# Per-batch expert adapter: down projection, GELU, up projection, residual, layer norm

A Trainium2 kernel in raw Bass, and a series of changes to it. Each change is traced through the code, then its result is given.

The kernel handles four batches, each with the weights of one of the experts, chosen by an index that SP loads at run time. SP, and ScalarE for the first piece of `x`, load inputs into `x_raw`, `w_raw` and `ln_gb`, which have one slot per batch. ScalarE, GpSimd and VectorE split most operands into a rounded `F32R` part and a remainder in two-slot buffers, and TensorE sums the products in `hid_ps` and then in `y_ps`, where the transposed residual is placed first. ScalarE applies the GELU with its bias, VectorE computes the layer norm with GpSimd supplying `rstd`, and SP stores the two-slot `result`; in the last batch ScalarE and GpSimd finish tile 1. All order between engines and transfers comes from explicit semaphores.

## The reference

~~~python
import numpy as np
import jax
import jax.numpy as jnp
def _softmax(x, axis=-1):
    return jax.nn.softmax(x, axis=axis)
def _gelu(x):
    return jax.nn.gelu(x, approximate=True)
def _silu(x):
    return jax.nn.silu(x)
def _sigmoid(x):
    return jax.nn.sigmoid(x)
def _layernorm(x, axis=-1, eps=1e-05):
    m = jnp.mean(x, axis=axis, keepdims=True)
    v = jnp.var(x, axis=axis, keepdims=True)
    return (x - m) / jnp.sqrt(v + eps)
def _scatter_add(tgt, idx, src, axis=0):
    return tgt.at[idx].add(src)
def _segment_sum(src, seg, n):
    return jax.ops.segment_sum(src, seg, n)
kernel_name = 'mk_cond_seq_d1_seqx_r4_b5667f'
def setup_inputs(seed: int=0):
    np.random.seed(seed)
    _w = jnp.asarray
    def _rec_inputs():
        import jax
        import jax.numpy as jnp
        _rk = jax.random.key(seed)
        x = -1.528e-05 + 0.9999 * jax.random.normal(jax.random.fold_in(_rk, 1), (4, 512, 512), jnp.float32)
        _lenS = 512 - jax.random.randint(jax.random.fold_in(_rk, 7), (4,), 0, max(1, 512 // 4) + 1, jnp.int32)
        _lenS2 = 512 - jax.random.randint(jax.random.fold_in(_rk, 8), (4,), 0, max(1, 512 // 4) + 1, jnp.int32)
        itok_B_1_2 = jax.random.randint(jax.random.fold_in(_rk, 11), (4,), 1, 3, jnp.int32)
        return (x, itok_B_1_2)
    x, itok_B_1_2 = _rec_inputs()
    def _L0_cond_setup():
        import jax, jax.numpy as jnp
        import numpy as np
        B, S, H = (8, 512, 512)
        BN = 256
        E = 3
        LN_EPS = 1e-05
        key = jax.random.key(seed)
        ks = jax.random.split(key, 8)
        stream = jax.random.randint(ks[0], (B,), 0, E, dtype=jnp.int32)
        hidden_states = jax.random.normal(ks[1], (B, S, H), dtype=jnp.float32)
        W_down = jax.random.normal(ks[2], (E, H, BN), dtype=jnp.float32) * 0.02
        b_down = jnp.zeros((E, BN), dtype=jnp.float32)
        W_up = jax.random.normal(ks[3], (E, BN, H), dtype=jnp.float32) * 0.02
        b_up = jnp.zeros((E, H), dtype=jnp.float32)
        ln_w = jnp.ones((E, H), dtype=jnp.float32)
        ln_b = jnp.zeros((E, H), dtype=jnp.float32)
        return {'stream': stream, 'hidden_states': hidden_states, 'W_down': W_down, 'b_down': b_down, 'W_up': W_up, 'b_up': b_up, 'ln_w': ln_w, 'ln_b': ln_b}
    _L0_cond_all = _L0_cond_setup()
    _L0_cond_in = {k: v for k, v in _L0_cond_all.items() if k in ('W_down', 'b_down', 'W_up', 'b_up', 'ln_w', 'ln_b')}
    del _L0_cond_all
    return {'x': x, 'itok_B_1_2': itok_B_1_2, 'L0_cond_W_down': _L0_cond_in['W_down'], 'L0_cond_b_down': _L0_cond_in['b_down'], 'L0_cond_W_up': _L0_cond_in['W_up'], 'L0_cond_b_up': _L0_cond_in['b_up'], 'L0_cond_ln_w': _L0_cond_in['ln_w'], 'L0_cond_ln_b': _L0_cond_in['ln_b']}
def reference(x, itok_B_1_2, L0_cond_W_down, L0_cond_b_down, L0_cond_W_up, L0_cond_b_up, L0_cond_ln_w, L0_cond_ln_b):
    import jax
    import jax.numpy as jnp
    def _L0_cond_ref(stream, hidden_states, W_down, b_down, W_up, b_up, ln_w, ln_b):
        import jax, jax.numpy as jnp
        import numpy as np
        B, S, H = (8, 512, 512)
        BN = 256
        E = 3
        LN_EPS = 1e-05
        Wd = W_down[stream]
        bd = b_down[stream]
        Wu = W_up[stream]
        bu = b_up[stream]
        g = ln_w[stream]
        b = ln_b[stream]
        residual = hidden_states
        h = jnp.einsum('bsh,bhk->bsk', hidden_states, Wd) + bd[:, None, :]
        h = jax.nn.gelu(h, approximate=False)
        h = jnp.einsum('bsk,bkh->bsh', h, Wu) + bu[:, None, :]
        h = residual + h
        mean = jnp.mean(h, axis=-1, keepdims=True)
        var = jnp.mean(jnp.square(h - mean), axis=-1, keepdims=True)
        h = (h - mean) * jax.lax.rsqrt(var + LN_EPS)
        return h * g[:, None, :] + b[:, None, :]
    x = _L0_cond_ref(itok_B_1_2, x, L0_cond_W_down, L0_cond_b_down, L0_cond_W_up, L0_cond_b_up, L0_cond_ln_w, L0_cond_ln_b)
    return x
_drawn_inputs = setup_inputs
def setup_inputs(seed=0):
    import zlib
    import numpy as np
    out = dict(_drawn_inputs(seed))
    spreads = {'L0_cond_b_down': (0.0, 0.416),
     'L0_cond_b_up': (0.0, 0.1),
     'L0_cond_ln_w': (1.0, 0.2),
     'L0_cond_ln_b': (0.0, 0.1)}
    factors = {}
    for name, (base, spread) in spreads.items():
        noise = np.random.default_rng([zlib.crc32(name.encode()), seed]).standard_normal(out[name].shape)
        drawn = base * np.exp(spread * noise) if base else spread * noise
        out[name] = jnp.asarray(drawn.astype(out[name].dtype))
    for name, factor in factors.items():
        out[name] = (out[name] * factor).astype(out[name].dtype)
    return out
~~~

## The kernel

This version passes the check below.

~~~python
from contextlib import ExitStack
import concourse.bass as bass
from concourse import mybir
F32 = mybir.dt.float32
F32R = mybir.dt.float32r
ACT = mybir.ActivationFunctionType
ALU = mybir.AluOpType
P = 128
WARM_UP_PRODUCTS = 12
EPS = 1e-5
DMA = 16
BIAS_PAD = 64
def conditional_adapter_kernel(
    nc: bass.Bass,
    x_cols: bass.AP,
    expert_of_batch: bass.AP,
    weights: bass.AP,
    ln_rows: bass.AP,
    out: bass.AP,
):
    B, _, KT, S = x_cols.shape
    H = KT * P
    BN = (weights.shape[2] - BIAS_PAD) // (2 * KT * P) * P
    JT = BN // P
    TT = S // P
    HALF = KT // 2
    BIAS0 = KT * BN
    WD_END = BIAS0 + 8
    WU0 = BIAS0 + BIAS_PAD
    WROW = WU0 + JT * H
    assert WROW == weights.shape[2] and JT + KT <= 8
    assert (B, KT, JT, TT) == (4, 4, 2, 4) and H <= 512 and S <= 512
    out_rows = out.rearrange("b (p t) h -> b p t h", t=TT)
    LAST = B - 1
    with ExitStack() as ctx:
        def sb(name, shape, dt=F32):
            return ctx.enter_context(nc.sbuf_tensor(name, shape, dt, align_bytes=64))
        def sem(name):
            return ctx.enter_context(nc.semaphore(name))
        x_raw = sb("x_raw", [P, B, KT, S])
        w_raw = sb("w_raw", [P, B, WROW])
        ln_gb = sb("ln_gb", [P, B, 2, H])
        x_res = sb("x_res", [P, 2, KT, S])
        x_hi = sb("x_hi", [P, 2, KT, S], F32R)
        x_lo = sb("x_lo", [P, 2, KT, S], F32R)
        wd_hi = sb("wd_hi", [P, 2, KT, BN], F32R)
        wd_lo = sb("wd_lo", [P, 2, KT, BN], F32R)
        wu_hi = sb("wu_hi", [P, 2, JT, H], F32R)
        wu_lo = sb("wu_lo", [P, 2, JT, H], F32R)
        hid_hi = sb("hid_hi", [P, 2, JT, S], F32R)
        hid_lo = sb("hid_lo", [P, 2, JT, S], F32R)
        result = sb("result", [P, 2, TT, H])
        stats = sb("stats", [P, 2, TT, 6])
        mean_var = sb("mean_var", [P, 2, TT, 2])
        var_eps = sb("var_eps", [P, 2, TT])
        rstd = sb("rstd", [P, 2, TT])
        minus_half = sb("minus_half", [P, TT])
        ident = sb("ident", [P, P])
        hid_ps = ctx.enter_context(nc.psum_tensor("hid_ps", [P, 2, JT, S], F32))
        y_ps = ctx.enter_context(nc.psum_tensor("y_ps", [P, TT, H], F32))
        def raw_wd(b, k0, k1):
            return w_raw[:, b, k0 * BN:k1 * BN].rearrange("q (k n) -> q k n", n=BN)
        def raw_wu(b, j0, j1):
            return w_raw[:, b, WU0 + j0 * H:WU0 + j1 * H].rearrange("q (j n) -> q j n", n=H)
        def bias_down(b, j):
            return w_raw[:, b, BIAS0 + j:BIAS0 + j + 1]
        def bias_up(b, k):
            return w_raw[:, b, BIAS0 + JT + k:BIAS0 + JT + k + 1]
        x_in = [[sem(f"x_in{b}{c}") for c in range(2)] for b in range(B)]
        first_wd_in = [sem(f"first_wd_in{c}") for c in range(2)]
        wd_in = [first_wd_in[1]] + [sem(f"wd_in{b}") for b in range(1, B)]
        wu_in = [sem(f"wu_in{b}") for b in range(B)]
        ln_in = [sem(f"ln_in{b}") for b in range(B)]
        stored = [[sem(f"stored{b}{c}") for c in range(2)] for b in range(LAST)]
        stored_last = [sem(f"stored_last{t}") for t in range(TT)]
        ident_zero = sem("ident_zero")
        ident_done = sem("ident_done")
        half_done = sem("half_done")
        first_wd_lo_done = sem("first_wd_lo_done")
        wd_lo_done = sem("wd_lo_done")
        wu_lo_done = sem("wu_lo_done")
        x_lo_done = sem("x_lo_done")
        rstd_done = sem("rstd_done")
        shifted = sem("shifted")
        first_wd_hi_done = sem("first_wd_hi_done")
        wd_hi_done = sem("wd_hi_done")
        wu_hi_done = sem("wu_hi_done")
        x_hi_done = sem("x_hi_done")
        x_res_done = sem("x_res_done")
        hid_hi_done = sem("hid_hi_done")
        hid_done = sem("hid_done")
        scaled = sem("scaled")
        early_x_hi_done = sem("early_x_hi_done")
        early_x_lo_done = sem("early_x_lo_done")
        hid_lo_done = sem("hid_lo_done")
        stats_done = sem("stats_done")
        mean_done = sem("mean_done")
        var_done = sem("var_done")
        centred = sem("centred")
        norm_done = sem("norm_done")
        last_norm_done = sem("last_norm_done")
        hid_ps_done = sem("hid_ps_done")
        res_placed = sem("res_placed")
        y_done = sem("y_done")
        EARLY = KT + HALF
        def psum_of_half(half):
            return LAST % 2 if half == 0 else 1 - LAST % 2
        def half_tokens(half):
            return slice(half * S // 2, (half + 1) * S // 2)
        SHARED_T = 1
        LAST_ON_DVE = [t for t in range(TT) if t != SHARED_T]
        block = ctx.enter_context(nc.Block())
        @block.sync
        def _(sp):
            expert = [sp.value_load(expert_of_batch[0:1, 0:1], min_val=0, max_val=weights.shape[0] - 1)]
            def row_of(b):
                return weights[bass.ds(expert[b], 1), :, :].rearrange("e q n -> (e q) n")
            def load_x(b, c):
                ks = slice(HALF * c, HALF * (c + 1))
                sp.dma_start(x_raw[:, b, ks, :], x_cols[b, :, ks, :]).then_inc(x_in[b][c], DMA)
            def load_wd(b):
                sp.dma_start(w_raw[:, b, 0:WD_END], row_of(b)[:, 0:WD_END]).then_inc(wd_in[b], DMA)
            def load_wu(b):
                sp.dma_start(w_raw[:, b, WU0:WROW], row_of(b)[:, WU0:WROW]).then_inc(wu_in[b], DMA)
            def load_ln(b):
                sp.dma_start(ln_gb[:, b, :, :].rearrange("q a h -> q (a h)"),
                             ln_rows[bass.ds(expert[b], 1), :].to_broadcast([P, 2 * H])).then_inc(ln_in[b], DMA)
            def store(b):
                for c in range(2):
                    ts = slice(2 * c, 2 * c + 2)
                    sp.wait_ge(norm_done, TT * b + 2 * c + 2)
                    sp.dma_start(out_rows[b, :, ts, :], result[:, b % 2, ts, :]).then_inc(stored[b][c], DMA)
            sp.dma_start(w_raw[:, 0, 0:HALF * BN], row_of(0)[:, 0:HALF * BN]).then_inc(first_wd_in[0], DMA)
            sp.dma_start(w_raw[:, 0, HALF * BN:WD_END], row_of(0)[:, HALF * BN:WD_END]).then_inc(first_wd_in[1], DMA)
            load_x(0, 1)
            load_wu(0)
            load_x(1, 0)
            load_x(1, 1)
            _, others = nc.values_load_multi_w_load_instructions(
                expert_of_batch[0:1, 1:B], engines=(mybir.EngineType.SP,), min_val=0, max_val=weights.shape[0] - 1)
            expert.extend(others)
            for b in range(1, B):
                if b > 1:
                    load_x(b, 0)
                    load_x(b, 1)
                load_wd(b)
                load_wu(b)
                load_ln(b - 1)
            load_ln(LAST)
            for b in range(LAST):
                store(b)
            for t in range(TT):
                if t == SHARED_T:
                    sp.wait_ge(shifted, 1)
                else:
                    sp.wait_ge(last_norm_done, LAST_ON_DVE.index(t) + 1)
                sp.dma_start(out_rows[LAST, :, t, :], result[:, LAST % 2, t, :]).then_inc(stored_last[t], DMA)
            for b in range(LAST):
                for c in range(2):
                    sp.wait_ge(stored[b][c], DMA)
            for t in range(TT):
                sp.wait_ge(stored_last[t], DMA)
        @block.gpsimd
        def _(pool):
            def lo_x(b, k):
                pool.wait_ge(x_hi_done, 2 * (b - 1) + k // HALF)
                nc.gpsimd.tensor_tensor(x_lo[:, b % 2, k, :], x_raw[:, b, k, :], x_hi[:, b % 2, k, :].bitcast(F32),
                                        ALU.subtract).then_inc(x_lo_done, 1)
            def lo_wd(b, c):
                pool.wait_ge(wd_hi_done, b)
                p, k0, k1 = b % 2, HALF * c, HALF * (c + 1)
                nc.gpsimd.tensor_tensor(wd_lo[:, p, k0:k1, :], raw_wd(b, k0, k1), wd_hi[:, p, k0:k1, :].bitcast(F32),
                                        ALU.subtract).then_inc(wd_lo_done, 1)
            def lo_wu(b, j):
                pool.wait_ge(wu_hi_done, b + 1)
                nc.gpsimd.tensor_tensor(wu_lo[:, b % 2, j, :], raw_wu(b, j, j + 1)[:, 0, :],
                                        wu_hi[:, b % 2, j, :].bitcast(F32), ALU.subtract).then_inc(wu_lo_done, 1)
            def inverse_std(b, t0, t1):
                pool.wait_ge(var_done, TT * b + t1)
                nc.gpsimd.tensor_tensor(rstd[:, b % 2, t0:t1], var_eps[:, b % 2, t0:t1], minus_half[:, t0:t1],
                                        ALU.pow).then_inc(rstd_done, t1 - t0)
            nc.gpsimd.memset(ident[:], 0.0).then_inc(ident_zero, 1)
            nc.gpsimd.memset(minus_half[:], -0.5).then_inc(half_done, 1)
            pool.wait_ge(ident_zero, 1)
            nc.gpsimd.affine_select(out=ident[:], in_=ident[:], compare_op=ALU.not_equal, fill=1.0, base=0,
                                    pattern=[[-1, P]], channel_multiplier=1).then_inc(ident_done, 1)
            pool.wait_ge(half_done, 1)
            pool.wait_ge(first_wd_hi_done, 1)
            nc.gpsimd.tensor_tensor(wd_lo[:, 0, :, P:BN], raw_wd(0, 0, KT)[:, :, P:BN],
                                    wd_hi[:, 0, :, P:BN].bitcast(F32), ALU.subtract).then_inc(first_wd_lo_done, 1)
            for b in range(B):
                for j in range(JT):
                    lo_wu(b, j)
                if b < LAST:
                    if b:
                        lo_x(b + 1, 0)
                        lo_x(b + 1, 1)
                    if b:
                        lo_wd(b + 1, 0)
                    lo_x(b + 1, 2)
                    lo_x(b + 1, 3)
                    if not b:
                        lo_wd(b + 1, 0)
                    lo_wd(b + 1, 1)
                    inverse_std(b, 0, 2)
                    inverse_std(b, 2, TT)
            for t in range(3):
                inverse_std(LAST, t, t + 1)
            pool.wait_ge(scaled, 1)
            nc.gpsimd.tensor_tensor(result[:, LAST % 2, SHARED_T, :], result[:, LAST % 2, SHARED_T, :],
                                    ln_gb[:, LAST, 1, :], ALU.add).then_inc(shifted, 1)
            inverse_std(LAST, 3, TT)
        @block.scalar
        def _(act):
            def hi_x(b, c):
                p, ks = b % 2, slice(HALF * c, HALF * (c + 1))
                act.wait_ge(x_in[b][c], DMA)
                if b >= 2 and c == 0:
                    act.wait_ge(hid_ps_done, JT * (b - 1))
                nc.scalar.activation(x_hi[:, p, ks, :], x_raw[:, b, ks, :], ACT.Copy).then_inc(x_hi_done, 1)
            def hi_wd(b):
                act.wait_ge(wd_in[b], DMA)
                nc.scalar.activation(wd_hi[:, b % 2, :, :], raw_wd(b, 0, KT), ACT.Copy).then_inc(wd_hi_done, 1)
            def hi_wu(b):
                act.wait_ge(wu_in[b], DMA)
                if b >= 2:
                    act.wait_ge(y_done, TT * (b - 1))
                nc.scalar.activation(wu_hi[:, b % 2, :, :], raw_wu(b, 0, JT), ACT.Copy).then_inc(wu_hi_done, 1)
            def residual(b):
                act.wait_ge(wd_in[b], DMA)
                if b >= 2:
                    act.wait_ge(res_placed, TT * (b - 1))
                for k in range(KT):
                    act.wait_ge(x_in[b][k // HALF], DMA)
                    nc.scalar.activation(x_res[:, b % 2, k, :], x_raw[:, b, k, :], ACT.Identity,
                                         bias=bias_up(b, k)).then_inc(x_res_done, 1)
            def gelu(b, j):
                p = b % 2
                act.wait_ge(hid_ps_done, JT * b + j + 1)
                nc.scalar.activation(hid_hi[:, p, j, :], hid_ps[:, p, j, :], ACT.Gelu,
                                     bias=bias_down(b, j)).then_inc(hid_hi_done, 1)
                nc.scalar.activation(hid_ps[:, p, j, :], hid_ps[:, p, j, :], ACT.Gelu,
                                     bias=bias_down(b, j)).then_inc(hid_done, 1)
            def gelu_half(half, j):
                p, q, tokens = LAST % 2, psum_of_half(half), half_tokens(half)
                act.wait_ge(hid_ps_done, JT * (LAST + half) + j + 1)
                nc.scalar.activation(hid_hi[:, p, j, tokens], hid_ps[:, q, j, 0:S // 2], ACT.Gelu,
                                     bias=bias_down(LAST, j)).then_inc(hid_hi_done, 1)
                nc.scalar.activation(hid_ps[:, q, j, 0:S // 2], hid_ps[:, q, j, 0:S // 2], ACT.Gelu,
                                     bias=bias_down(LAST, j)).then_inc(hid_done, 1)
            act.dma_start(x_raw[:, 0, 0:HALF, :], x_cols[0, :, 0:HALF, :]).then_inc(x_in[0][0], DMA)
            nc.scalar.preload_act_table(ACT.Gelu)
            for c in range(2):
                act.wait_ge(first_wd_in[c], DMA)
            nc.scalar.activation(wd_hi[:, 0, :, P:BN], raw_wd(0, 0, KT)[:, :, P:BN],
                                 ACT.Copy).then_inc(first_wd_hi_done, 1)
            residual(0)
            gelu(0, 0)
            hi_wu(0)
            gelu(0, 1)
            hi_x(1, 1)
            hi_wd(1)
            for b in range(1, B):
                hi_wu(b)
                residual(b)
                if b < LAST:
                    hi_x(b + 1, 0)
                    hi_wd(b + 1)
                    gelu(b, 0)
                    gelu(b, 1)
                    hi_x(b + 1, 1)
            for half in range(2):
                for j in range(JT):
                    gelu_half(half, j)
            act.wait_ge(rstd_done, TT * LAST + SHARED_T + 1)
            act.wait_ge(centred, TT * LAST + SHARED_T + 1)
            nc.scalar.activation(result[:, LAST % 2, SHARED_T, :], y_ps[:, SHARED_T, :], ACT.Copy,
                                 scale=rstd[:, LAST % 2, SHARED_T:SHARED_T + 1]).then_inc(scaled, 1)
        @block.vector
        def _(dve):
            def split_x(b, k):
                p, n = b % 2, KT * b + k + 1
                dve.wait_ge(x_in[b][k // HALF], DMA)
                nc.vector.tensor_copy(x_hi[:, p, k, :], x_raw[:, b, k, :]).then_inc(early_x_hi_done, 1)
                dve.wait_ge(early_x_hi_done, n)
                nc.vector.tensor_tensor(x_lo[:, p, k, :], x_raw[:, b, k, :], x_hi[:, p, k, :].bitcast(F32),
                                        ALU.subtract).then_inc(early_x_lo_done, 1)
            def lo_hidden(b, j):
                p = b % 2
                dve.wait_ge(hid_done, JT * b + j + 1)
                nc.vector.tensor_tensor(hid_lo[:, p, j, :], hid_ps[:, p, j, :], hid_hi[:, p, j, :].bitcast(F32),
                                        ALU.subtract).then_inc(hid_lo_done, 1)
            def lo_hidden_half(half, j):
                p, q, tokens = LAST % 2, psum_of_half(half), half_tokens(half)
                dve.wait_ge(hid_done, JT * (LAST + half) + j + 1)
                nc.vector.tensor_tensor(hid_lo[:, p, j, tokens], hid_ps[:, q, j, 0:S // 2],
                                        hid_hi[:, p, j, tokens].bitcast(F32), ALU.subtract).then_inc(hid_lo_done, 1)
            def tile_stats(b, t):
                dve.wait_ge(y_done, TT * b + t + 1)
                nc.vector.bn_stats(stats[:, b % 2, t, :], y_ps[:, t, :]).then_inc(stats_done, 1)
            def moments(b, t):
                dve.wait_ge(stats_done, TT * b + t + 1)
                nc.vector.bn_aggr(mean_var[:, b % 2, t, :], stats[:, b % 2, t, :]).then_inc(mean_done, 1)
            def shift_var(b, t0, t1):
                dve.wait_ge(mean_done, TT * b + t1)
                nc.vector.tensor_scalar(var_eps[:, b % 2, t0:t1], mean_var[:, b % 2, t0:t1, 1], EPS, None,
                                        ALU.add).then_inc(var_done, t1 - t0)
            def centre(b, t):
                p = b % 2
                dve.wait_ge(mean_done, TT * b + t + 1)
                if t == 0:
                    dve.wait_ge(ln_in[b], DMA)
                nc.vector.scalar_tensor_tensor(out=y_ps[:, t, :], in0=y_ps[:, t, :], scalar=mean_var[:, p, t, 0:1],
                                               in1=ln_gb[:, b, 0, :], op0=ALU.subtract,
                                               op1=ALU.mult).then_inc(centred, 1)
            def finish(b, t):
                p, n = b % 2, TT * b + t + 1
                dve.wait_ge(rstd_done, n)
                dve.wait_ge(centred, n)
                if b >= 2:
                    dve.wait_ge(stored[b - 2][t // 2], DMA)
                nc.vector.scalar_tensor_tensor(out=result[:, p, t, :], in0=y_ps[:, t, :], scalar=rstd[:, p, t:t + 1],
                                               in1=ln_gb[:, b, 1, :], op0=ALU.mult, op1=ALU.add).then_inc(
                                                   last_norm_done if b == LAST else norm_done, 1)
            for k in range(KT):
                split_x(0, k)
            split_x(1, 0)
            for j in range(JT):
                lo_hidden(0, j)
            split_x(1, 1)
            for b in range(LAST):
                for t in range(0, TT, 2):
                    tile_stats(b, t)
                    tile_stats(b, t + 1)
                    moments(b, t)
                    moments(b, t + 1)
                    shift_var(b, t, t + 2)
                    centre(b, t)
                    centre(b, t + 1)
                if b + 1 < LAST:
                    finish(b, 0)
                    finish(b, 1)
                    lo_hidden(b + 1, 0)
                    finish(b, 2)
                    finish(b, 3)
                    lo_hidden(b + 1, 1)
                else:
                    finish(b, 0)
                    lo_hidden_half(0, 0)
                    finish(b, 1)
                    lo_hidden_half(0, 1)
                    finish(b, 2)
                    lo_hidden_half(1, 0)
                    finish(b, 3)
            for t in range(TT):
                tile_stats(LAST, t)
                moments(LAST, t)
                shift_var(LAST, t, t + 1)
                centre(LAST, t)
                if t in LAST_ON_DVE:
                    finish(LAST, t)
                if t == 0:
                    lo_hidden_half(1, 1)
        @block.tensor
        def _(pe):
            def warm_up():
                pe.wait_ge(ident_done, 1)
                for _ in range(WARM_UP_PRODUCTS):
                    nc.tensor.matmul(y_ps[:, 0, 0:P], ident[:], ident[:], start=True, stop=True)
            def down_whole(j):
                for k in range(KT):
                    if k % HALF == 0:
                        pe.wait_ge(x_in[0][k // HALF], DMA)
                        pe.wait_ge(first_wd_in[k // HALF], DMA)
                    last = nc.tensor.matmul(hid_ps[:, 0, j, :], raw_wd(0, k, k + 1)[:, 0, j * P:(j + 1) * P],
                                            x_raw[:, 0, k, :], start=(k == 0), stop=(k == KT - 1))
                last.then_inc(hid_ps_done, 1)
            def x_hi_ready(b, k):
                if KT * b + k < EARLY:
                    pe.wait_ge(early_x_hi_done, KT * b + k + 1)
                else:
                    pe.wait_ge(x_hi_done, 2 * (b - 1) + k // HALF)
            def x_lo_ready(b, k):
                if KT * b + k < EARLY:
                    pe.wait_ge(early_x_lo_done, KT * b + k + 1)
                else:
                    pe.wait_ge(x_lo_done, KT * (b - 1) + k + 1 - HALF)
            def wd_hi_ready(b):
                if b == 0:
                    pe.wait_ge(first_wd_hi_done, 1)
                else:
                    pe.wait_ge(wd_hi_done, b)
            def wd_lo_ready(b, k):
                if b == 0:
                    pe.wait_ge(first_wd_lo_done, 1)
                else:
                    pe.wait_ge(wd_lo_done, 2 * (b - 1) + k // HALF + 1)
            def down(b, j, first):
                p = b % 2
                cols = slice(j * P, (j + 1) * P)
                for k in range(KT):
                    if first:
                        wd_hi_ready(b)
                        x_hi_ready(b, k)
                    nc.tensor.matmul(hid_ps[:, p, j, :], wd_hi[:, p, k, cols], x_hi[:, p, k, :],
                                     start=(k == 0), stop=False)
                    if first:
                        x_lo_ready(b, k)
                    nc.tensor.matmul(hid_ps[:, p, j, :], wd_hi[:, p, k, cols], x_lo[:, p, k, :],
                                     start=False, stop=False)
                    if first:
                        wd_lo_ready(b, k)
                    last = nc.tensor.matmul(hid_ps[:, p, j, :], wd_lo[:, p, k, cols], x_hi[:, p, k, :],
                                            start=False, stop=(k == KT - 1))
                last.then_inc(hid_ps_done, 1)
            def down_half(half, j):
                b, p, q = LAST, LAST % 2, psum_of_half(half)
                cols = slice(j * P, (j + 1) * P)
                tokens = half_tokens(half)
                for k in range(KT):
                    if (half, j) == (0, 0):
                        wd_hi_ready(b)
                        x_hi_ready(b, k)
                    nc.tensor.matmul(hid_ps[:, q, j, 0:S // 2], wd_hi[:, p, k, cols], x_hi[:, p, k, tokens],
                                     start=(k == 0), stop=False)
                    if (half, j) == (0, 0):
                        x_lo_ready(b, k)
                    nc.tensor.matmul(hid_ps[:, q, j, 0:S // 2], wd_hi[:, p, k, cols], x_lo[:, p, k, tokens],
                                     start=False, stop=False)
                    if (half, j) == (0, 0):
                        wd_lo_ready(b, k)
                    last = nc.tensor.matmul(hid_ps[:, q, j, 0:S // 2], wd_lo[:, p, k, cols], x_hi[:, p, k, tokens],
                                            start=False, stop=(k == KT - 1))
                last.then_inc(hid_ps_done, 1)
            def place_residual(b, t):
                pe.wait_ge(x_res_done, KT * (b + 1))
                if b:
                    pe.wait_ge(norm_done, TT * (b - 1) + t + 1)
                for k in range(KT):
                    last = nc.tensor.matmul(y_ps[:, t, k * P:(k + 1) * P], x_res[:, b % 2, k, t * P:(t + 1) * P],
                                            ident[:], start=(k == 0), stop=False, is_transpose=True,
                                            skip_group_check=True)
                last.then_inc(res_placed, 1)
            def up(b, t, j):
                p = b % 2
                rows = slice(t * P, (t + 1) * P)
                n = JT * b + j + 1
                if b == LAST and t >= 2:
                    n += JT
                if t == 0 or (t == 2 and b == LAST):
                    pe.wait_ge(hid_hi_done, n)
                    pe.wait_ge(wu_hi_done, b + 1)
                    pe.wait_ge(wu_lo_done, JT * b + j + 1)
                nc.tensor.matmul(y_ps[:, t, :], hid_hi[:, p, j, rows], wu_hi[:, p, j, :],
                                 start=False, stop=False, skip_group_check=True)
                nc.tensor.matmul(y_ps[:, t, :], hid_hi[:, p, j, rows], wu_lo[:, p, j, :],
                                 start=False, stop=False, skip_group_check=True)
                if t == 0 or (t == 2 and b == LAST):
                    pe.wait_ge(hid_lo_done, n)
                last = nc.tensor.matmul(y_ps[:, t, :], hid_lo[:, p, j, rows], wu_hi[:, p, j, :],
                                        start=False, stop=(j == JT - 1), skip_group_check=True)
                if j == JT - 1:
                    last.then_inc(y_done, 1)
            warm_up()
            for b in range(LAST):
                if b == 0:
                    down_whole(0)
                else:
                    down(b, 0, True)
                down(b, 1, b == 0)
                for t in range(TT if b == 0 else 2):
                    place_residual(b, t)
                for t, j in [(0, 0), (1, 0), (0, 1), (1, 1)]:
                    up(b, t, j)
                for t in range(2, TT):
                    if b:
                        place_residual(b, t)
                    for j in range(JT):
                        up(b, t, j)
            down_half(0, 0)
            down_half(0, 1)
            down_half(1, 0)
            place_residual(LAST, 0)
            place_residual(LAST, 1)
            up(LAST, 0, 0)
            up(LAST, 0, 1)
            down_half(1, 1)
            up(LAST, 1, 0)
            up(LAST, 1, 1)
            for t in range(2, TT):
                place_residual(LAST, t)
                for j in range(JT):
                    up(LAST, t, j)
def kernel(x, itok_B_1_2, L0_cond_W_down, L0_cond_b_down, L0_cond_W_up, L0_cond_b_up, L0_cond_ln_w, L0_cond_ln_b):
    import numpy as np
    import concourse.bacc as bacc
    from concourse.bass_utils import run_bass_kernel_spmd
    x = np.asarray(x)
    B, S, H = x.shape
    E, _, BN = L0_cond_W_down.shape
    kt, jt, tt = H // P, BN // P, S // P
    by_partition = lambda a, n: np.asarray(a).reshape(E, n, P, -1).transpose(0, 2, 1, 3).reshape(E, P, -1)
    biases = np.concatenate([by_partition(L0_cond_b_down, jt), by_partition(L0_cond_b_up, kt)], axis=2)
    arrays = {
        "x_cols": np.ascontiguousarray(x.reshape(B, P, tt, kt, P).transpose(0, 4, 3, 2, 1).reshape(B, P, kt, S)),
        "expert_of_batch": np.ascontiguousarray(np.asarray(itok_B_1_2).reshape(1, B)),
        "weights": np.concatenate([by_partition(L0_cond_W_down, kt),
                                   np.pad(biases, ((0, 0), (0, 0), (0, BIAS_PAD - jt - kt))),
                                   by_partition(L0_cond_W_up, jt)], axis=2),
        "ln_rows": np.concatenate([np.asarray(L0_cond_ln_w), np.asarray(L0_cond_ln_b)], axis=1),
    }
    nc = bacc.Bacc("TRN2", target_bir_lowering=False, num_devices=1)
    ins = [nc.dram_tensor(name, a.shape, mybir.dt.from_np(a.dtype), kind="ExternalInput").ap()
           for name, a in arrays.items()]
    out = nc.dram_tensor("out", (B, S, H), F32, kind="ExternalOutput").ap()
    conditional_adapter_kernel(nc, *ins, out)
    r = run_bass_kernel_spmd(nc, [arrays], core_ids=[0])
    return r.results[0]["out"]
~~~

## The check

Each version is built for the chip and then run in the instruction-level simulator with its race detector on. The run must end, and the outputs must be finite and agree with the reference within bounds. A version can fail by a data race (a PSUM bank conflict among them), a semaphore race, a deadlock, NaN or inf, wrong values, a read of memory that it has not written, or a refusal by the build. The simulator fills memory that was never written with NaN and refuses most reads of bytes that still belong to an earlier tile.

## Change 1, to the kernel above

~~~diff
--- before.py
+++ after.py
@@ -18,12 +18,12 @@
     ln_rows: bass.AP,
     out: bass.AP,
 ):
-    B, _, KT, S = x_cols.shape
+    B, _, _, HALF, S = x_cols.shape
+    KT = 2 * HALF
     H = KT * P
     BN = (weights.shape[2] - BIAS_PAD) // (2 * KT * P) * P
     JT = BN // P
     TT = S // P
-    HALF = KT // 2
     BIAS0 = KT * BN
     WD_END = BIAS0 + 8
     WU0 = BIAS0 + BIAS_PAD
@@ -108,7 +108,10 @@
         def half_tokens(half):
             return slice(half * S // 2, (half + 1) * S // 2)
         SHARED_T = 1
-        LAST_ON_DVE = [t for t in range(TT) if t != SHARED_T]
+        SPLIT_T = 2
+        DVE_COLS = slice(0, H // 2)
+        ACT_COLS = slice(H // 2, H)
+        LAST_ON_DVE = [0, 2, 3]
         block = ctx.enter_context(nc.Block())
         @block.sync
         def _(sp):
@@ -117,7 +120,7 @@
                 return weights[bass.ds(expert[b], 1), :, :].rearrange("e q n -> (e q) n")
             def load_x(b, c):
                 ks = slice(HALF * c, HALF * (c + 1))
-                sp.dma_start(x_raw[:, b, ks, :], x_cols[b, :, ks, :]).then_inc(x_in[b][c], DMA)
+                sp.dma_start(x_raw[:, b, ks, :], x_cols[b, c]).then_inc(x_in[b][c], DMA)
             def load_wd(b):
                 sp.dma_start(w_raw[:, b, 0:WD_END], row_of(b)[:, 0:WD_END]).then_inc(wd_in[b], DMA)
             def load_wu(b):
@@ -132,7 +135,6 @@
                     sp.dma_start(out_rows[b, :, ts, :], result[:, b % 2, ts, :]).then_inc(stored[b][c], DMA)
             sp.dma_start(w_raw[:, 0, 0:HALF * BN], row_of(0)[:, 0:HALF * BN]).then_inc(first_wd_in[0], DMA)
             sp.dma_start(w_raw[:, 0, HALF * BN:WD_END], row_of(0)[:, HALF * BN:WD_END]).then_inc(first_wd_in[1], DMA)
-            load_x(0, 1)
             load_wu(0)
             load_x(1, 0)
             load_x(1, 1)
@@ -154,6 +156,8 @@
                     sp.wait_ge(shifted, 1)
                 else:
                     sp.wait_ge(last_norm_done, LAST_ON_DVE.index(t) + 1)
+                    if t == SPLIT_T:
+                        sp.wait_ge(shifted, 2)
                 sp.dma_start(out_rows[LAST, :, t, :], result[:, LAST % 2, t, :]).then_inc(stored_last[t], DMA)
             for b in range(LAST):
                 for c in range(2):
@@ -204,12 +208,16 @@
                     lo_wd(b + 1, 1)
                     inverse_std(b, 0, 2)
                     inverse_std(b, 2, TT)
-            for t in range(3):
-                inverse_std(LAST, t, t + 1)
+            inverse_std(LAST, 0, 1)
+            inverse_std(LAST, 1, 2)
             pool.wait_ge(scaled, 1)
             nc.gpsimd.tensor_tensor(result[:, LAST % 2, SHARED_T, :], result[:, LAST % 2, SHARED_T, :],
                                     ln_gb[:, LAST, 1, :], ALU.add).then_inc(shifted, 1)
+            inverse_std(LAST, 2, 3)
             inverse_std(LAST, 3, TT)
+            pool.wait_ge(scaled, 2)
+            nc.gpsimd.tensor_tensor(result[:, LAST % 2, SPLIT_T, ACT_COLS], result[:, LAST % 2, SPLIT_T, ACT_COLS],
+                                    ln_gb[:, LAST, 1, ACT_COLS], ALU.add).then_inc(shifted, 1)
         @block.scalar
         def _(act):
             def hi_x(b, c):
@@ -248,15 +256,16 @@
                                      bias=bias_down(LAST, j)).then_inc(hid_hi_done, 1)
                 nc.scalar.activation(hid_ps[:, q, j, 0:S // 2], hid_ps[:, q, j, 0:S // 2], ACT.Gelu,
                                      bias=bias_down(LAST, j)).then_inc(hid_done, 1)
-            act.dma_start(x_raw[:, 0, 0:HALF, :], x_cols[0, :, 0:HALF, :]).then_inc(x_in[0][0], DMA)
+            for c in range(2):
+                act.dma_start(x_raw[:, 0, HALF * c:HALF * (c + 1), :], x_cols[0, c]).then_inc(x_in[0][c], DMA)
             nc.scalar.preload_act_table(ACT.Gelu)
             for c in range(2):
                 act.wait_ge(first_wd_in[c], DMA)
             nc.scalar.activation(wd_hi[:, 0, :, P:BN], raw_wd(0, 0, KT)[:, :, P:BN],
                                  ACT.Copy).then_inc(first_wd_hi_done, 1)
             residual(0)
+            hi_wu(0)
             gelu(0, 0)
-            hi_wu(0)
             gelu(0, 1)
             hi_x(1, 1)
             hi_wd(1)
@@ -276,6 +285,11 @@
             act.wait_ge(centred, TT * LAST + SHARED_T + 1)
             nc.scalar.activation(result[:, LAST % 2, SHARED_T, :], y_ps[:, SHARED_T, :], ACT.Copy,
                                  scale=rstd[:, LAST % 2, SHARED_T:SHARED_T + 1]).then_inc(scaled, 1)
+            act.wait_ge(rstd_done, TT * LAST + SPLIT_T + 1)
+            act.wait_ge(centred, TT * LAST + SPLIT_T + 1)
+            act.wait_ge(stored[LAST - 2][SPLIT_T // 2], DMA)
+            nc.scalar.activation(result[:, LAST % 2, SPLIT_T, ACT_COLS], y_ps[:, SPLIT_T, ACT_COLS], ACT.Copy,
+                                 scale=rstd[:, LAST % 2, SPLIT_T:SPLIT_T + 1]).then_inc(scaled, 1)
         @block.vector
         def _(dve):
             def split_x(b, k):
@@ -313,7 +327,7 @@
                 nc.vector.scalar_tensor_tensor(out=y_ps[:, t, :], in0=y_ps[:, t, :], scalar=mean_var[:, p, t, 0:1],
                                                in1=ln_gb[:, b, 0, :], op0=ALU.subtract,
                                                op1=ALU.mult).then_inc(centred, 1)
-            def finish(b, t):
+            def finish(b, t, cols=slice(0, H)):
                 p, n = b % 2, TT * b + t + 1
                 dve.wait_ge(rstd_done, n)
                 dve.wait_ge(centred, n)
@@ -502,7 +516,8 @@
     by_partition = lambda a, n: np.asarray(a).reshape(E, n, P, -1).transpose(0, 2, 1, 3).reshape(E, P, -1)
     biases = np.concatenate([by_partition(L0_cond_b_down, jt), by_partition(L0_cond_b_up, kt)], axis=2)
     arrays = {
-        "x_cols": np.ascontiguousarray(x.reshape(B, P, tt, kt, P).transpose(0, 4, 3, 2, 1).reshape(B, P, kt, S)),
+        "x_cols": np.ascontiguousarray(
+            x.reshape(B, P, tt, 2, kt // 2, P).transpose(0, 3, 5, 4, 2, 1).reshape(B, 2, P, kt // 2, S)),
         "expert_of_batch": np.ascontiguousarray(np.asarray(itok_B_1_2).reshape(1, B)),
         "weights": np.concatenate([by_partition(L0_cond_W_down, kt),
                                    np.pad(biases, ((0, 0), (0, 0), (0, BIAS_PAD - jt - kt))),
~~~

The change loads `x` from a half-major layout, issues both first-batch halves from the ScalarE queue, moves `hi_wu(0)` ahead of `gelu(0, 0)`, and adds a ScalarE and GpSimd path for `ACT_COLS` of tile `SPLIT_T`. Two things are to be checked: whether the new `x_cols` order fills `x_raw` as before, and whether all writers of `result[:, LAST % 2, SPLIT_T, ACT_COLS]` are mutually ordered.

The host splits feature index `k` into `(c, kk)` with `k = 2c + kk`, and the transpose gives batch, `c`, partition, `kk`, token. `x_cols[b, c]` is thus `[128, 2, 512]`, and it lands at `x_raw[:, b, 2c:2c + 2, :]`, the same `k` and token columns that the old layout filled. `HALF` is 2 and `KT` is 4, and each `x_in[0][c]` has one transfer.

For `ACT_COLS` of tile 2, ScalarE writes after `rstd_done` at 15, `centred` at 15 and `stored[1][1]` at 16. GpSimd adds after `scaled` at 2. `finish` gained `cols`, yet its body still writes `result[:, p, t, :]` from `y_ps[:, t, :]`, and 2 is in `LAST_ON_DVE`. `finish(LAST, 2)` waits for those same three counts and never for `scaled`.

ScalarE, in `ACT_COLS`, and VectorE may therefore read `y_ps[:, 2, :]` together. That tile is 512 fp32, one whole bank, and the Trainium skill's PSUM page counts two reads as a collision. Their `result` writes overlap too, but each instruction reads `y_ps` before it writes.

Verdict: it fails with a data race.

Result: the version failed with a data race.

~~~text
PsumBankConflict: PSUM bank conflict (core 0): DVE READ(y_ps) and the earlier Activation READ(y_ps) both use PSUM bank 6, partitions 0-31, and nothing orders them: the earlier instruction is Activation instruction #53 and engine DVE is only synchronized with Activation instructions through #52. Two engines may not access one 2048-byte PSUM bank within the same 32-partition quadrant at the same time, reads included and whether or not their bytes overlap (here partitions 0-127 on Activation and 0-127 on DVE): the bank is one single-ported RAM per partition and the hardware does not arbitrate. On trn2 the NEFF runs to completion and NRT reports TRAINIUM_NC_ERROR_TYPE_PSUM_COLLISION (NRT_EXEC_COMPLETED_WITH_ERR, code 1004), a colliding read can return corrupted data and a colliding Activation or DVE write is mostly dropped; measured for every pairing of a PE write, an Activation read or write and a DVE read or write in one block, clean across quadrants and across banks. Order the two with a semaphore wait, or put them on different banks. (neuron-cc's scheduler fences such pairs, in a pass concourse does not run; Tile serializes the accesses to each PSUM bank.)
[cut]
~~~

## Change 2, to the kernel above

~~~diff
--- before.py
+++ after.py
@@ -18,7 +18,8 @@
     ln_rows: bass.AP,
     out: bass.AP,
 ):
-    B, _, KT, S = x_cols.shape
+    B, _, _, HALF, S = x_cols.shape
+    KT = 2 * HALF
     H = KT * P
     BN = (weights.shape[2] - BIAS_PAD) // (2 * KT * P) * P
     JT = BN // P
@@ -117,7 +118,7 @@
                 return weights[bass.ds(expert[b], 1), :, :].rearrange("e q n -> (e q) n")
             def load_x(b, c):
                 ks = slice(HALF * c, HALF * (c + 1))
-                sp.dma_start(x_raw[:, b, ks, :], x_cols[b, :, ks, :]).then_inc(x_in[b][c], DMA)
+                sp.dma_start(x_raw[:, b, ks, :], x_cols[b, c]).then_inc(x_in[b][c], DMA)
             def load_wd(b):
                 sp.dma_start(w_raw[:, b, 0:WD_END], row_of(b)[:, 0:WD_END]).then_inc(wd_in[b], DMA)
             def load_wu(b):
@@ -132,7 +133,6 @@
                     sp.dma_start(out_rows[b, :, ts, :], result[:, b % 2, ts, :]).then_inc(stored[b][c], DMA)
             sp.dma_start(w_raw[:, 0, 0:HALF * BN], row_of(0)[:, 0:HALF * BN]).then_inc(first_wd_in[0], DMA)
             sp.dma_start(w_raw[:, 0, HALF * BN:WD_END], row_of(0)[:, HALF * BN:WD_END]).then_inc(first_wd_in[1], DMA)
-            load_x(0, 1)
             load_wu(0)
             load_x(1, 0)
             load_x(1, 1)
@@ -248,15 +248,16 @@
                                      bias=bias_down(LAST, j)).then_inc(hid_hi_done, 1)
                 nc.scalar.activation(hid_ps[:, q, j, 0:S // 2], hid_ps[:, q, j, 0:S // 2], ACT.Gelu,
                                      bias=bias_down(LAST, j)).then_inc(hid_done, 1)
-            act.dma_start(x_raw[:, 0, 0:HALF, :], x_cols[0, :, 0:HALF, :]).then_inc(x_in[0][0], DMA)
+            for c in range(2):
+                act.dma_start(x_raw[:, 0, HALF * c:HALF * (c + 1), :], x_cols[0, c]).then_inc(x_in[0][c], DMA)
             nc.scalar.preload_act_table(ACT.Gelu)
             for c in range(2):
                 act.wait_ge(first_wd_in[c], DMA)
             nc.scalar.activation(wd_hi[:, 0, :, P:BN], raw_wd(0, 0, KT)[:, :, P:BN],
                                  ACT.Copy).then_inc(first_wd_hi_done, 1)
             residual(0)
+            hi_wu(0)
             gelu(0, 0)
-            hi_wu(0)
             gelu(0, 1)
             hi_x(1, 1)
             hi_wd(1)
@@ -502,7 +503,8 @@
     by_partition = lambda a, n: np.asarray(a).reshape(E, n, P, -1).transpose(0, 2, 1, 3).reshape(E, P, -1)
     biases = np.concatenate([by_partition(L0_cond_b_down, jt), by_partition(L0_cond_b_up, kt)], axis=2)
     arrays = {
-        "x_cols": np.ascontiguousarray(x.reshape(B, P, tt, kt, P).transpose(0, 4, 3, 2, 1).reshape(B, P, kt, S)),
+        "x_cols": np.ascontiguousarray(
+            x.reshape(B, P, tt, 2, kt // 2, P).transpose(0, 3, 5, 4, 2, 1).reshape(B, 2, P, kt // 2, S)),
         "expert_of_batch": np.ascontiguousarray(np.asarray(itok_B_1_2).reshape(1, B)),
         "weights": np.concatenate([by_partition(L0_cond_W_down, kt),
                                    np.pad(biases, ((0, 0), (0, 0), (0, BIAS_PAD - jt - kt))),
~~~

The change stores `x_cols` half by half, issues both first-batch halves from the ScalarE queue, and moves `hi_wu(0)` ahead of `gelu(0, 0)`. Two things are to be checked: whether the host transpose and `x_cols[b, c]` put the same values at the same places in `x_raw`, and whether `hi_wu(0)` can complete without anything that `gelu(0, 0)` produces.

The host reshapes the features to `(2, kt // 2, P)`, so feature index `k` is `2c + kk`, and transposes to batch, `c`, partition, `kk`, `tt`, row. `x_cols[b, c]` is then `[128, 2, 512]` with token column `t * 128 + p`. `load_x`, or ScalarE's own loop for batch 0, writes it to `x_raw[:, b, 2c:2c + 2, :]`, so feature `k * 128 + q` sits at partition `q`, index `k`, where `down_whole` and `split_x` read it. Both definitions of `HALF` give 2. With `load_x(0, 1)` gone from SP, `x_in[0][1]` is raised by one ScalarE transfer of 16, and its waiters ask for 16.

`hi_wu(0)` waits for `wu_in[0]` alone, since `b >= 2` is false. SP issues `load_wu(0)` behind two other loads, with no semaphore wait ahead of it. The instruction reads `w_raw`, from which `gelu(0, 0)` also only reads its bias, and writes slot 0 of `wu_hi`, which `gelu(0, 0)` does not touch. `gelu(0, 0)` needs `hid_ps_done` at 1 from `down_whole(0)`, which stands behind `warm_up`'s wait for `ident_done` and itself waits only for `x_in[0]` and `first_wd_in`. `wu_hi_done` still rises in batch order, so no waiter's count shifts.

Verdict: it passes the check.

Result: the version passed the check.

## Change 3, on top of change 2

~~~diff
--- before.py
+++ after.py
@@ -24,7 +24,6 @@
     BN = (weights.shape[2] - BIAS_PAD) // (2 * KT * P) * P
     JT = BN // P
     TT = S // P
-    HALF = KT // 2
     BIAS0 = KT * BN
     WD_END = BIAS0 + 8
     WU0 = BIAS0 + BIAS_PAD
@@ -133,6 +132,7 @@
                     sp.dma_start(out_rows[b, :, ts, :], result[:, b % 2, ts, :]).then_inc(stored[b][c], DMA)
             sp.dma_start(w_raw[:, 0, 0:HALF * BN], row_of(0)[:, 0:HALF * BN]).then_inc(first_wd_in[0], DMA)
             sp.dma_start(w_raw[:, 0, HALF * BN:WD_END], row_of(0)[:, HALF * BN:WD_END]).then_inc(first_wd_in[1], DMA)
+            load_x(0, 1)
             load_wu(0)
             load_x(1, 0)
             load_x(1, 1)
~~~

The change drops the second definition of `HALF`, leaving the one from the shape of `x_cols`, and adds `load_x(0, 1)` to the SP queue. Two things are to be checked: whether `HALF` equals half of `KT` wherever it is used, and whether `x_in[0][1]` reaching `DMA` means that every write to `x_raw[:, 0, HALF:KT, :]` has landed.

`B, _, _, HALF, S = x_cols.shape` reads the fourth size of the host array, `kt // 2`, which is 2, and `KT = 2 * HALF` is 4. The dropped line computed that same 2. Slices such as `HALF * c` and indices such as `k // HALF` therefore keep their values.

The version it starts from already has ScalarE load `x_cols[0, c]` for `c` in 0 and 1. Its second transfer writes `x_raw[:, 0, 2:4, :]` and raises `x_in[0][1]` by 16. `load_x(0, 1)` on SP now writes the same bytes and raises the same semaphore by 16. Neither issue has a wait on `x_in[0][1]` before it, and the two use different queues, so the two writes are unordered.

The readers in `down_whole`, `residual` and `split_x` wait for 16 of 32. The Trainium skill's DMA page says that engines count separately, so 16 can be eight engines of each transfer, with other partitions unwritten. Any such reading involves the second transfer, whose write already conflicts when it is issued.

Verdict: it fails with a data race.

Result: the version failed with a data race.

~~~text
RaceCondition: Single-core race (core 0)
WRITE(x_raw) without proper synchronization with prior op WRITE(x_raw) that updates x_in01 to 16, but this WRITE only waited on x_in01 >= 0. Both are SDMA packets (numbered per (queue, engine) ring, over the whole run, in the order their producers registered them): prior is packets on HWDGE queue of Activation (qActDynamicHW) engines 0,1,2,3,4,5,6,7,8,9,10,11,12,13,14,15 (#1 on engine 0); current is packets on HWDGE queue of SP (qSPDynamicHW) engines 0,1,2,3,4,5,6,7,8,9,10,11,12,13,14,15 (#2 on engine 0): different DMA queues, and nothing but a waited semaphore orders packets across queues. Re [cut]
[cut]
~~~

## Change 4, on top of change 2

~~~diff
--- before.py
+++ after.py
@@ -24,7 +24,6 @@
     BN = (weights.shape[2] - BIAS_PAD) // (2 * KT * P) * P
     JT = BN // P
     TT = S // P
-    HALF = KT // 2
     BIAS0 = KT * BN
     WD_END = BIAS0 + 8
     WU0 = BIAS0 + BIAS_PAD
@@ -109,7 +108,10 @@
         def half_tokens(half):
             return slice(half * S // 2, (half + 1) * S // 2)
         SHARED_T = 1
-        LAST_ON_DVE = [t for t in range(TT) if t != SHARED_T]
+        SPLIT_T = 2
+        DVE_COLS = slice(0, H // 2)
+        ACT_COLS = slice(H // 2, H)
+        LAST_ON_DVE = [0, 2, 3]
         block = ctx.enter_context(nc.Block())
         @block.sync
         def _(sp):
@@ -204,12 +206,16 @@
                     lo_wd(b + 1, 1)
                     inverse_std(b, 0, 2)
                     inverse_std(b, 2, TT)
-            for t in range(3):
-                inverse_std(LAST, t, t + 1)
+            inverse_std(LAST, 0, 1)
+            inverse_std(LAST, 1, 2)
             pool.wait_ge(scaled, 1)
             nc.gpsimd.tensor_tensor(result[:, LAST % 2, SHARED_T, :], result[:, LAST % 2, SHARED_T, :],
                                     ln_gb[:, LAST, 1, :], ALU.add).then_inc(shifted, 1)
+            inverse_std(LAST, 2, 3)
             inverse_std(LAST, 3, TT)
+            pool.wait_ge(scaled, 2)
+            nc.gpsimd.tensor_tensor(result[:, LAST % 2, SPLIT_T, ACT_COLS], result[:, LAST % 2, SPLIT_T, ACT_COLS],
+                                    ln_gb[:, LAST, 1, ACT_COLS], ALU.add).then_inc(shifted, 1)
         @block.scalar
         def _(act):
             def hi_x(b, c):
@@ -277,6 +283,11 @@
             act.wait_ge(centred, TT * LAST + SHARED_T + 1)
             nc.scalar.activation(result[:, LAST % 2, SHARED_T, :], y_ps[:, SHARED_T, :], ACT.Copy,
                                  scale=rstd[:, LAST % 2, SHARED_T:SHARED_T + 1]).then_inc(scaled, 1)
+            act.wait_ge(rstd_done, TT * LAST + SPLIT_T + 1)
+            act.wait_ge(centred, TT * LAST + SPLIT_T + 1)
+            act.wait_ge(stored[LAST - 2][SPLIT_T // 2], DMA)
+            nc.scalar.activation(result[:, LAST % 2, SPLIT_T, ACT_COLS], y_ps[:, SPLIT_T, ACT_COLS], ACT.Copy,
+                                 scale=rstd[:, LAST % 2, SPLIT_T:SPLIT_T + 1]).then_inc(scaled, 1)
         @block.vector
         def _(dve):
             def split_x(b, k):
@@ -314,14 +325,15 @@
                 nc.vector.scalar_tensor_tensor(out=y_ps[:, t, :], in0=y_ps[:, t, :], scalar=mean_var[:, p, t, 0:1],
                                                in1=ln_gb[:, b, 0, :], op0=ALU.subtract,
                                                op1=ALU.mult).then_inc(centred, 1)
-            def finish(b, t):
+            def finish(b, t, cols=slice(0, H)):
                 p, n = b % 2, TT * b + t + 1
                 dve.wait_ge(rstd_done, n)
                 dve.wait_ge(centred, n)
                 if b >= 2:
                     dve.wait_ge(stored[b - 2][t // 2], DMA)
-                nc.vector.scalar_tensor_tensor(out=result[:, p, t, :], in0=y_ps[:, t, :], scalar=rstd[:, p, t:t + 1],
-                                               in1=ln_gb[:, b, 1, :], op0=ALU.mult, op1=ALU.add).then_inc(
+                nc.vector.scalar_tensor_tensor(out=result[:, p, t, cols], in0=y_ps[:, t, cols],
+                                               scalar=rstd[:, p, t:t + 1], in1=ln_gb[:, b, 1, cols],
+                                               op0=ALU.mult, op1=ALU.add).then_inc(
                                                    last_norm_done if b == LAST else norm_done, 1)
             for k in range(KT):
                 split_x(0, k)
@@ -357,8 +369,11 @@
                 tile_stats(LAST, t)
                 moments(LAST, t)
                 shift_var(LAST, t, t + 1)
+                if t == TT - 1:
+                    dve.wait_ge(scaled, 2)
+                    finish(LAST, SPLIT_T, DVE_COLS)
                 centre(LAST, t)
-                if t in LAST_ON_DVE:
+                if t == 0 or t == TT - 1:
                     finish(LAST, t)
                 if t == 0:
                     lo_hidden_half(1, 1)
~~~

The change splits the last batch's tile `SPLIT_T` by columns between VectorE and a ScalarE and GpSimd pair, and drops the second `HALF` definition. Two things are to be checked: whether the store of tile `SPLIT_T` starts only after every write to its `result` columns has completed, and whether VectorE's wait for `scaled` to reach 2 depends only on work that VectorE has already issued.

Tile 2 of the last batch has three writers in `result`. VectorE's `finish(LAST, SPLIT_T, DVE_COLS)` writes columns 0 to 255 and raises `last_norm_done` to 2, after `finish(LAST, 0)` made it 1. ScalarE writes columns 256 to 511 and raises `scaled` to 2. GpSimd then adds `ln_gb` into those columns in place and raises `shifted` to 2.

SP's store of tile 2 takes the `else` branch and waits for `last_norm_done` at `LAST_ON_DVE.index(2) + 1`, which is 2. That count implies ScalarE's write, since VectorE waited for `scaled` at 2. It implies nothing about GpSimd's add, which starts from the same `scaled` count. SP's only wait on `shifted` is for 1, at tile 1.

VectorE's wait itself can end: `scaled` at 2 needs `centred` and `rstd_done` at 15 and `stored[1][1]`, which rest on `centre(LAST, 2)`, `shift_var(LAST, 2, 3)` and batch 1's `finish` calls, all issued earlier. The store therefore reads `ACT_COLS` while GpSimd may still be writing them.

Verdict: it fails with a data race.

Result: the version failed with a data race.

~~~text
RaceCondition: Single-core race (core 0)
READ(result) without proper synchronization with prior op WRITE(result) which is Pool instruction #45, but this READ is only synchronized with Pool instructions through #43. The current op is SDMA packets on HWDGE queue of SP (qSPDynamicHW) engines 0,1,2,3,4,5,6,7,8,9,10,11,12,13,14,15 (#27 on engine 0).
Prior Instruction I-278 :  PL TensorTensor wait:S[scaled]>=2 out=[dt.float32@result_set+3328:[[4096, 128], [1, 256]]] in=[dt.float32@result_set+3328:[[4096, 128], [1, 256]], dt.float32@ln_gb_set+3840:[[4096, 128], [1, 256]]] op=AluOpType.add  update:S[shifted]++1
[cut]
~~~
